# Rebalancing of late weight splits, the last probability split and routing, plus filler matmuls that keep TensorE warm

A Trainium2 kernel in raw Bass, reviewed for correctness before it was run.

## The reference

~~~python
import numpy as np
import jax
import jax.numpy as jnp
def _softmax(x, axis=-1):
    return jax.nn.softmax(x, axis=axis)
def _gelu(x):
    return jax.nn.gelu(x, approximate=True)
def _silu(x):
    return jax.nn.silu(x)
def _sigmoid(x):
    return jax.nn.sigmoid(x)
def _layernorm(x, axis=-1, eps=1e-05):
    m = jnp.mean(x, axis=axis, keepdims=True)
    v = jnp.var(x, axis=axis, keepdims=True)
    return (x - m) / jnp.sqrt(v + eps)
def _scatter_add(tgt, idx, src, axis=0):
    return tgt.at[idx].add(src)
def _segment_sum(src, seg, n):
    return jax.ops.segment_sum(src, seg, n)
kernel_name = 'mk_decoder_postln_d1_seqx_r8_675d49'
def setup_inputs(seed: int=0):
    np.random.seed(seed)
    _w = jnp.asarray
    def _rec_inputs():
        import jax
        import jax.numpy as jnp
        _rk = jax.random.key(seed)
        x = -0.000125 + 0.9999 * jax.random.normal(jax.random.fold_in(_rk, 1), (4, 256, 256), jnp.float32)
        _lenS = 256 - jax.random.randint(jax.random.fold_in(_rk, 7), (4,), 0, max(1, 256 // 4) + 1, jnp.int32)
        _lenS2 = 256 - jax.random.randint(jax.random.fold_in(_rk, 8), (4,), 0, max(1, 256 // 4) + 1, jnp.int32)
        itok_BxS_13_99985 = jax.random.randint(jax.random.fold_in(_rk, 11), (4, 256), 13, 99986, jnp.int32)
        _ctx_2048P = jax.random.normal(jax.random.fold_in(_rk, 12), (4, 16, 256), jnp.float32)
        _ctx_2048c = jax.random.dirichlet(jax.random.fold_in(_rk, 512), 0.3 * jnp.ones((16,), jnp.float32), (4, 256))
        _ctx_2048t = jnp.einsum('bsk,bkd->bsd', _ctx_2048c, _ctx_2048P)
        _ctx_2048t = _ctx_2048t * jax.lax.rsqrt(jnp.mean(jnp.square(_ctx_2048t)) + 1e-12) * 0.953939
        ctx_2048 = 6.82029e-06 + 0.0200006 * (_ctx_2048t + 0.3 * jax.random.normal(jax.random.fold_in(_rk, 612), (4, 256, 256), jnp.float32))
        return (x, itok_BxS_13_99985, ctx_2048)
    x, itok_BxS_13_99985, ctx_2048 = _rec_inputs()
    def _L0_attn_setup():
        import math
        import jax, jax.numpy as jnp
        import numpy as np
        D_MODEL = 256
        NUM_HEADS = 16
        key = jax.random.key(seed)
        k1, k2, k3, k4, k5 = jax.random.split(key, 5)
        s = 1.0 / math.sqrt(D_MODEL)
        return {'in_features': jax.random.normal(k1, (2, 256, D_MODEL), dtype=jnp.float32), 'q_proj': jax.random.normal(k2, (D_MODEL, D_MODEL), dtype=jnp.float32) * s, 'k_proj': jax.random.normal(k3, (D_MODEL, D_MODEL), dtype=jnp.float32) * s, 'v_proj': jax.random.normal(k4, (D_MODEL, D_MODEL), dtype=jnp.float32) * s, 'o_proj': jax.random.normal(k5, (D_MODEL, D_MODEL), dtype=jnp.float32) * s}
    _L0_attn_all = _L0_attn_setup()
    _L0_attn_in = {k: v for k, v in _L0_attn_all.items() if k in ('q_proj', 'k_proj', 'v_proj', 'o_proj')}
    del _L0_attn_all
    def _L0_xattn_setup():
        import jax, jax.numpy as jnp
        import numpy as np
        B, S, D = (4, 512, 256)
        E = 4
        F = 1024 // E
        VOCAB = 12500
        key = jax.random.key(seed)
        k1, k2, k3, k4, k5 = jax.random.split(key, 5)
        hidden_states = jax.random.normal(k1, (B, S, D), dtype=jnp.float32)
        token_ids = jax.random.randint(k2, (B, S), 0, VOCAB, dtype=jnp.int64)
        Wg = jax.random.normal(k3, (E, F, D), dtype=jnp.float32) * 0.02
        Wu = jax.random.normal(k4, (E, F, D), dtype=jnp.float32) * 0.02
        Wd = jax.random.normal(k5, (E, D, F), dtype=jnp.float32) * 0.02
        return {'hidden_states': hidden_states, 'token_ids': token_ids, 'Wg': Wg, 'Wu': Wu, 'Wd': Wd}
    _L0_xattn_all = _L0_xattn_setup()
    _L0_xattn_in = {k: v for k, v in _L0_xattn_all.items() if k in ()}
    del _L0_xattn_all
    def _L0_ffn_setup():
        import jax, jax.numpy as jnp
        import numpy as np
        D_MODEL = 256
        D_FF = 1024
        N_EXPERTS = 4
        B, S = (2, 256)
        key = jax.random.key(seed)
        ks = jax.random.split(key, 6)
        scale = 0.02
        return {'hidden_states': jax.random.normal(ks[0], (B, S, D_MODEL), dtype=jnp.float32), 'Wr': jax.random.normal(ks[1], (D_MODEL, N_EXPERTS), dtype=jnp.float32) * scale, 'br': jnp.zeros((N_EXPERTS,), dtype=jnp.float32), 'Wg': jax.random.normal(ks[2], (N_EXPERTS, D_MODEL, D_FF), dtype=jnp.float32) * scale, 'Wu': jax.random.normal(ks[3], (N_EXPERTS, D_MODEL, D_FF), dtype=jnp.float32) * scale, 'Wd': jax.random.normal(ks[4], (N_EXPERTS, D_FF, D_MODEL), dtype=jnp.float32) * scale}
    _L0_ffn_all = _L0_ffn_setup()
    _L0_ffn_in = {k: v for k, v in _L0_ffn_all.items() if k in ('Wr', 'br', 'Wg', 'Wu', 'Wd')}
    del _L0_ffn_all
    return {'x': x, 'itok_BxS_13_99985': itok_BxS_13_99985, 'ctx_2048': ctx_2048, 'L0_attn_q_proj': _L0_attn_in['q_proj'], 'L0_attn_k_proj': _L0_attn_in['k_proj'], 'L0_attn_v_proj': _L0_attn_in['v_proj'], 'L0_attn_o_proj': _L0_attn_in['o_proj'], 'L0_ffn_Wr': _L0_ffn_in['Wr'], 'L0_ffn_br': _L0_ffn_in['br'], 'L0_ffn_Wg': _L0_ffn_in['Wg'], 'L0_ffn_Wu': _L0_ffn_in['Wu'], 'L0_ffn_Wd': _L0_ffn_in['Wd']}
def reference(x, itok_BxS_13_99985, ctx_2048, L0_attn_q_proj, L0_attn_k_proj, L0_attn_v_proj, L0_attn_o_proj, L0_ffn_Wr, L0_ffn_br, L0_ffn_Wg, L0_ffn_Wu, L0_ffn_Wd):
    import jax
    import jax.numpy as jnp
    def _L0_attn_ref(in_features, q_proj, k_proj, v_proj, o_proj):
        import math
        import jax, jax.numpy as jnp
        import numpy as np
        D_MODEL = 256
        NUM_HEADS = 16
        B, S, D = in_features.shape
        H = NUM_HEADS
        d_k = D // H
        def proj(W):
            return (in_features @ W.T).reshape(B, S, H, d_k).transpose(0, 2, 1, 3)
        Q, K, V = (proj(q_proj), proj(k_proj), proj(v_proj))
        scores = jnp.einsum('bhqd,bhkd->bhqk', Q, K) / math.sqrt(d_k)
        causal = jnp.triu(jnp.ones((S, S), dtype=bool), k=1)
        scores = jnp.where(causal, -jnp.inf, scores)
        attn = jax.nn.softmax(scores, axis=-1)
        out = jnp.einsum('bhqk,bhkd->bhqd', attn, V)
        out = out.transpose(0, 2, 1, 3).reshape(B, S, D)
        return out @ o_proj.T
    def _L0_xattn_ref(hidden_states, token_ids, Wg, Wu, Wd):
        import jax, jax.numpy as jnp
        import numpy as np
        B, S, D = (4, 512, 256)
        E = 4
        F = 1024 // E
        VOCAB = 12500
        tokens_per_expert = VOCAB // E
        tid = jnp.clip(token_ids, 0, VOCAB - 1)
        expert_ids = jnp.minimum(tid // tokens_per_expert, E - 1)
        out = jnp.zeros_like(hidden_states)
        for e in range(E):
            g = jax.nn.silu(jnp.einsum('bsd,fd->bsf', hidden_states, Wg[e]))
            u = jnp.einsum('bsd,fd->bsf', hidden_states, Wu[e])
            y = jnp.einsum('bsf,df->bsd', g * u, Wd[e])
            out = jnp.where((expert_ids == e)[..., None], y, out)
        return out
    def _L0_ffn_ref(hidden_states, Wr, br, Wg, Wu, Wd):
        import jax, jax.numpy as jnp
        import numpy as np
        D_MODEL = 256
        D_FF = 1024
        N_EXPERTS = 4
        B, S = (2, 256)
        b, s, d = hidden_states.shape
        x = hidden_states.reshape(-1, d)
        logits = x @ Wr + br
        probs = jax.nn.softmax(logits, axis=-1)
        top_w, top_idx = jax.lax.top_k(probs, 1)
        g = jnp.einsum('td,edf->tef', x, Wg)
        u = jnp.einsum('td,edf->tef', x, Wu)
        h = jax.nn.silu(g) * u
        y = jnp.einsum('tef,efd->ted', h, Wd)
        sel = jnp.take_along_axis(y, top_idx[:, :, None], axis=1)[:, 0]
        out = sel * top_w
        return out.reshape(b, s, d)
    x = _layernorm(x + _L0_attn_ref(x, L0_attn_q_proj, L0_attn_k_proj, L0_attn_v_proj, L0_attn_o_proj), axis=-1)
    x = _layernorm(x + _L0_xattn_ref(x, itok_BxS_13_99985, ctx_2048, ctx_2048, ctx_2048), axis=-1)
    x = _layernorm(x + _L0_ffn_ref(x, L0_ffn_Wr, L0_ffn_br, L0_ffn_Wg, L0_ffn_Wu, L0_ffn_Wd), axis=-1)
    return x
_drawn_inputs = setup_inputs
def setup_inputs(seed=0):
    import zlib
    import numpy as np
    out = dict(_drawn_inputs(seed))
    spreads = {'L0_ffn_br': (0.0, 0.8)}
    factors = {'L0_ffn_Wr': 5.642, 'L0_ffn_Wg': 4.766, 'L0_ffn_Wu': 4.685, 'L0_ffn_Wd': 4.697}
    for name, (base, spread) in spreads.items():
        noise = np.random.default_rng([zlib.crc32(name.encode()), seed]).standard_normal(out[name].shape)
        drawn = base * np.exp(spread * noise) if base else spread * noise
        out[name] = jnp.asarray(drawn.astype(out[name].dtype))
    for name, factor in factors.items():
        out[name] = (out[name] * factor).astype(out[name].dtype)
    return out
~~~

## The kernel before

This version passed the check below.

Parts that the change does not touch are left out, as marked.

~~~python
from contextlib import ExitStack
import numpy as np
import concourse.bass as bass
import concourse.mybir as mybir
F32, F16, BF16, I32 = mybir.dt.float32, mybir.dt.float16, mybir.dt.bfloat16, mybir.dt.int32
ALU, ACT, AX = mybir.AluOpType, mybir.ActivationFunctionType, mybir.AxisListType
P = 128
B, S, D = 4, 256, 256
H, DK = 16, 16
E, F = 4, 1024
T = B * S
NT = T // P
TB = S // P
NK = D // P
NF = F // P
NS = NT + E - 1
G = 4
NG = H // G
PAIRS = H // 2
VT = 3 * TB
STEPS = B * NG
AHEAD = NG + 1
SLOT = 64
ROW = D + 2
VOCAB_PART = 12500 // E
W_SCALE = 256.0
EPS = 1e-5
NEG = -3.0e38
PAD_TOKEN = 4096.0
NOWHERE = 8192.0
FIRST = 7
PARTS = ((0, FIRST), (FIRST, NS))
NR3 = (E - 1) * T + NS * P
CH = 1024
NCTX = E * NK * D // CH
EW = 2 * NK * F + NF * D
NCH = NCTX + E * EW // CH
RING = 4
LATE = 7
DOWN = 2 * NK * F
def build(nc, x_tok, xT, ids, wqkvT, woT, ctxT, Wr, br, Wf, out):
    ctx = ExitStack()
    with ctx:
        def sb(name, shape, dt):
            return ctx.enter_context(nc.sbuf_tensor(name, shape, dt))
        def sem(name):
            return ctx.enter_context(nc.semaphore(name))
        wf_hi = sb("wf_hi", [P, E * EW], F16)
        wf_lo = sb("wf_lo", [P, E * EW], F16)
        ring = sb("ring", [P, RING * CH], F32)
# ... lines 51 to 100 left out
        ARENA = 71 * 1024
        arena = sb("arena", [P, ARENA // 4], F32)
        at = [0]
        def carve(shape, dt):
            n = int(np.prod(shape))
            size = n * (4 if dt in (F32, I32) else 2)
# ... lines 107 to 117 left out
        QT = [carve([H, S], F16) for _ in range(2)]
        KT = [carve([PAIRS, S], F16) for _ in range(2)]
# ... lines 120 to 138 left out
        XS = carve([NS, ROW], F32)
# ... lines 140 to 150 left out
        ps = ctx.enter_context(nc.psum_tensor("ps", [P, 8, 512], F32))
        def ps16(k, rows=slice(0, P)):
            return ps[rows, k, :].bitcast(F16)
        sorted2 = nc.dram_tensor("sorted2", [NS * P, ROW], F32, kind="Internal").ap()
        sorted3 = nc.dram_tensor("sorted3", [NR3, ROW], F32, kind="Internal").ap()
# ... lines 156 to 170 left out
        oT_rdy, oT_hi, oT_lo, wo_rdy, res1, bn1, mv1, rs1, x1_rdy = (sem(n) for n in (
            "oT_rdy", "oT_hi", "oT_lo", "wo_rdy", "res1", "bn1", "mv1", "rs1", "x1_rdy"))
        link_v, link_g = sem("link_v"), sem("link_g")
        oh_rdy, cnt_rdy, cnt_sb, pos_rdy, tile_rdy = (sem(n) for n in ("oh_rdy", "cnt_rdy", "cnt_sb", "pos_rdy", "tile_rdy"))
        scat2, scat3 = sem("scat2"), sem("scat3")
        scat_out = [sem(f"scat_out{i}") for i in range(2)]
        ld2 = [sem(f"ld2_{i}") for i in range(NS)]
        ld3 = [sem(f"ld3_{i}") for i in range(NS)]
        a2T, a2hi, a2lo, z_rdy, sg2, h2, h2T, h2hi, h2lo, y2, r2, bn2, mv2, rs2, x2_rdy, x2T_rdy, x2T_sb, lg_rdy = (
            sem(n) for n in ("a2T", "a2hi", "a2lo", "z_rdy", "sg2", "h2", "h2T", "h2hi", "h2lo", "y2", "r2", "bn2", "mv2",
                             "rs2", "x2_rdy", "x2T_rdy", "x2T_sb", "lg_rdy"))
        lg_sb, ex_rdy, w_rdy, row_rdy = (sem(n) for n in ("lg_sb", "ex_rdy", "w_rdy", "row_rdy"))
        c_scaled, c_lo_late = sem("c_scaled"), sem("c_lo_late")
        a3T, a3hi, a3lo, gu_a, gu_b, sg3, h3, h3T, h3hi, h3lo, y3, r3, mv3, rs3, f3 = (
            sem(n) for n in ("a3T", "a3hi", "a3lo", "gu_a", "gu_b", "sg3", "h3", "h3T", "h3hi", "h3lo", "y3",
                             "r3", "mv3", "rs3", "f3"))
        def bank_qk(tt):
            return (0, 2, 3, 5)[tt] if tt < 2 * TB else (0, 2)[tt % 2]
        def bank_v(tt):
            return (1, 7, 4, 6)[tt] if tt < 2 * TB else (1, 7)[tt % 2]
        def bank_kT(tt):
            return bank_qk(tt) if tt < 2 * TB else 0
        def bank_qT(tt):
            return bank_v(tt) if tt < 2 * TB else 1
        def chunk_dst(c, hi):
            if c < NCTX:
                return (ctx_hi if hi else ctx_lo)[:, c * CH:(c + 1) * CH]
# ... lines 198 to 206 left out
        ATT_CHUNKS = NCH - LATE - RING
        CTX_AT = 8
        ORDER = list(range(NCTX, NCH))
        ORDER = ORDER[:CTX_AT] + list(range(NCTX)) + ORDER[CTX_AT:]
        def staged(n):
            if n >= NCH - LATE:
                return late[n - (NCH - LATE)], in_late[n - (NCH - LATE)], 16
# ... lines 214 to 217 left out
        def _(sp):
# ... lines 219 to 229 left out
            for scratch, rows in ((sorted2, NS * P), (sorted3, NR3)):
                sp.dma_start(scratch.rearrange("(n p) d -> p n d", p=P),
                             fill[:, :].unsqueeze(1).to_broadcast([P, rows // P, ROW])).then_inc(filled, 16)
            def load(n):
                if n < RING:
                    if n * CH < NK * T:
# ... lines 236 to 238 left out
                elif n >= NCH - LATE:
                    sp.wait_ge(res1, NT)
                else:
                    sp.wait_ge(c_lo, n - RING + 1)
                c = ORDER[n]
                src = (ctxT[:, c * CH:(c + 1) * CH] if c < NCTX else
                       Wf[:, (c - NCTX) * CH:(c - NCTX + 1) * CH])
                dst, arrived, _ = staged(n)
                sp.dma_start(dst, src).then_inc(arrived, 16)
            def max_rows(b):
                sp.wait_ge(mT_done, b + 1)
                for par in range(2):
                    row = par * SLOT + 3 * DK
                    src = par * 2 * PAIRS
                    sp.dma_start(QT[b % 3][row:row + 2, par::2, :],
                                 mT[src:src + 2 * PAIRS, :]).then_inc(m_row, 16)
            max_rows(0)
            n = 0
            for step in range(STEPS):
                if step % NG == NG - 2 and step + 2 < STEPS:
                    max_rows(step // NG + 1)
                while n < min(step + RING, NCH - LATE):
                    load(n)
                    n += 1
            sp.wait_ge(scat2, 16 * NT)
            for i in range(NS):
                sp.dma_start(XS[:, i, :], sorted2[i * P:(i + 1) * P, :]).then_inc(ld2[i], 16)
            while n < NCH:
                load(n)
                n += 1
            sp.wait_ge(row_rdy, 1)
            rows = [sp.value_load(row_i[0:1, i:i + 1], min_val=0, max_val=NR3 - P) for i in range(NS)]
            sp.wait_ge(scat3, 16 * NS)
            for i in range(NS):
                sp.dma_start(XS[:, i, :], sorted3[bass.ds(rows[i], P), :]).then_inc(ld3[i], 16)
        @block.gpsimd
        def _(pool):
# ... lines 276 to 331 left out
            def scatter2(b):
                for j in range(TB):
                    tt = TB * b + j
                    pool.wait_ge(x1_rdy, tt + 1)
                    g.indirect_dma_start(sorted2[:, :], bass.IndirectOffsetOnAxis(ap=pos_i[:, tt:tt + 1], axis=0),
                                         X1[:, tt, :], None, bounds_check=NS * P - 1,
                                         oob_is_err=False).then_inc(scat2, 16)
            for n in range(STEPS):
                b, gr = divmod(n, NG)
                if gr == NG - 1 and b >= 1:
                    pool.wait_ge(mv1, TB * b)
                    inv_std(mv[:, :, 1], TB, rs1)
                pool.wait_ge(exped, 2 * n + 2)
                if n >= 2:
                    pool.wait_ge(av_rdy, n - 1)
                g.tensor_tensor(Pl[n % 2], Pf, Ph[n % 2], ALU.subtract).then_inc(p_lo, 1)
                if gr == 0 and b >= 2:
                    if b == 2:
                        pool.wait_ge(filled, 32)
                        pool.wait_ge(pos_rdy, 1)
                    scatter2(b - 2)
            scatter2(B - 2)
            pool.wait_ge(mv1, NT)
            inv_std(mv[:, :, 1], TB, rs1)
            scatter2(B - 1)
            def late_lo(m):
                pool.wait_ge(c_scaled, m + 1)
                c = ORDER[NCH - LATE + m]
                g.tensor_tensor(chunk_dst(c, False), late[m], chunk_dst(c, True), ALU.subtract).then_inc(c_lo_late, 1)
            for i in range(NS):
                pool.wait_ge(mv2, i + 1)
                link(g.tensor_scalar(veps[:, i % 2:i % 2 + 1], mv[:, i % 2, 1:2], EPS, None, ALU.add))
                g.tensor_tensor(rstd[:, i % 2:i % 2 + 1], veps[:, i % 2:i % 2 + 1], minus_half[:, 0:1],
                                ALU.pow).then_inc(rs2, 1)
                if i % 2 == 0 and i // 2 < LATE:
                    late_lo(i // 2)
            for m in range((NS + 1) // 2, LATE):
                late_lo(m)
            for part, (first, last) in enumerate(PARTS):
                pool.wait_ge(pos_rdy, part + 2)
                pool.wait_ge(w_rdy, part + 1)
                for i in range(first, last):
                    g.indirect_dma_start(sorted3[:, :], bass.IndirectOffsetOnAxis(ap=pos_i[:, i:i + 1], axis=0),
                                         X2[:, i, :], None, bounds_check=NR3 - 1,
                                         oob_is_err=False).then_inc(scat3, 16)
            for i in range(NS):
                pool.wait_ge(mv3, i + 1)
                link(g.tensor_scalar(veps[:, i % 2:i % 2 + 1], mv[:, i % 2, 1:2], EPS, None, ALU.add))
                g.tensor_tensor(rstd[:, i % 2:i % 2 + 1], veps[:, i % 2:i % 2 + 1], minus_half[:, 0:1],
                                ALU.pow).then_inc(rs3, 1)
                pool.wait_ge(f3, i + 1)
                g.indirect_dma_start(out, bass.IndirectOffsetOnAxis(ap=out_i[:, i:i + 1], axis=0),
                                     fin[i % 2], None, bounds_check=T - 1,
                                     oob_is_err=False).then_inc(scat_out[i % 2], 16)
            for i in range(2):
                pool.wait_ge(scat_out[i], 16 * ((NS + 1 - i) // 2))
        @block.scalar
        def _(act):
            a = nc.scalar
            def split_hi(n):
                src, arrived, value = staged(n)
                act.wait_ge(arrived, value)
                if ORDER[n] < NCTX:
                    act.wait_ge(proj_v, NT)
                a.activation(chunk_dst(ORDER[n], True), src, ACT.Copy, scale=W_SCALE).then_inc(c_hi, 1)
            def x_split(b):
                act.wait_ge(in_xT[b], 16)
                a.activation(xTv_hi[:, :, b * S:(b + 1) * S], xT_st[:, :, b * S:(b + 1) * S],
                             ACT.Copy).then_inc(x_hi, 1)
            def proj_hi(tt):
                j = tt % 2
# ... lines 403 to 410 left out
                a.activation(Ks[j][:, :, 0:3:2, :], qk[:, 1].unsqueeze(2).to_broadcast(rep), ACT.Copy,
                             scale=1 / W_SCALE).then_inc(qkv_hi, 1)
                a.activation(Qs[j][:, :, 0:2, :], qk[:, 0].unsqueeze(2).to_broadcast(rep), ACT.Copy,
                             scale=1 / W_SCALE).then_inc(qkv_hi, 1)
                act.wait_ge(proj_v, tt + 1)
                if tt >= VT:
                    act.wait_ge(av_rdy, NG * ((tt - VT) // TB + 1))
                a.activation(Vs[:, tt % VT, :, 0:DK],
                             ps[:, bank_v(tt), 0:D].rearrange("p (h c) -> p h c", h=H), ACT.Copy,
                             scale=1 / W_SCALE).then_inc(qkv_hi, 1)
            def q_odds(tt):
                b, j = divmod(tt, TB)
                act.wait_ge(qT_rdy, tt + 1)
                a.activation(QT[b % 3][SLOT:P, 1::2, j * P:(j + 1) * P],
                             ps16(bank_qT(tt), slice(SLOT, P)).rearrange("p (h t) -> p h t", h=PAIRS),
                             ACT.Copy).then_inc(q_odd, 1)
            x_split(0)
            for k in range(NK):
                act.wait_ge(in_wqkv[k], 16)
                a.activation(wqkv_hi[:, k], wqkv_st[:, k], ACT.Copy, scale=W_SCALE).then_inc(w_hi, 1)
            x_split(1)
            def exps(b, g):
                n = NG * b + g
                act.wait_ge(st_rdy, n + 1)
                if n >= 2:
                    act.wait_ge(av_rdy, n - 1)
                a.activation(Ph[n % 2], ps[:, 3:6, :], ACT.Exp, scale=DK ** -0.5).then_inc(exped, 1)
                if n >= 1:
                    act.wait_ge(p_lo, n)
                a.activation(Pf, ps[:, 3:6, :], ACT.Exp, scale=DK ** -0.5).then_inc(exped, 1)
            def o_hi(b):
                act.wait_ge(oT_rdy, b + 1)
                if b >= 1:
                    act.wait_ge(wo_rdy, TB * b)
                a.activation(OT_hi, ps[:, 7, :].rearrange("p (j k t) -> p j k t", j=TB, k=NK),
                             ACT.Copy).then_inc(oT_hi, 1)
            proj_hi(0)
            proj_hi(1)
# ... lines 449 to 456 left out
            act.wait_ge(in_wo, 16)
            a.activation(wo_hi, wo_st, ACT.Copy, scale=W_SCALE).then_inc(w_hi, 1)
            n = 0
            for step in range(STEPS):
                b, g = divmod(step, NG)
                exps(b, g)
                if b + 2 < B:
# ... lines 464 to 469 left out
                    elif g == 2:
                        q_odds(tt + 1)
                if g == 0 and b >= 1:
                    o_hi(b - 1)
                if step >= 1 and n < ATT_CHUNKS:
                    split_hi(n)
                    n += 1
            o_hi(B - 1)
            def exps_router(part):
                first, last = PARTS[part]
                act.wait_ge(lg_sb, part + 1)
                a.activation(ex[:, first:last, :], lg[:, first:last, :], ACT.Exp).then_inc(ex_rdy, 1)
            while n < NCH - LATE:
                split_hi(n)
                n += 1
            for s in range(NS + 6):
                if s // 2 < LATE:
                    if s % 2 == 0:
                        split_hi(n)
                        n += 1
                    else:
                        act.wait_ge(c_hi, n)
                        a.activation(late[s // 2], late[s // 2], ACT.Copy, scale=W_SCALE).then_inc(c_scaled, 1)
                if s < NS:
                    act.wait_ge(a2T, s + 1)
                    if s >= 2:
                        act.wait_ge(z_rdy, s - 1)
                    a.activation(a_hi[s % 2], ps[:, 0, 0:D].rearrange("p (k t) -> p k t", k=NK),
                                 ACT.Copy).then_inc(a2hi, 1)
                i = s - 1
                if 0 <= i < NS:
                    act.wait_ge(z_rdy, i + 1)
                    if i >= 1:
                        act.wait_ge(h2, i)
                    a.activation(sg[:, 0:D], ps[:, 2, 0:D], ACT.Silu, scale=1 / W_SCALE).then_inc(sg2, 1)
                i = s - 2
                if 0 <= i < NS:
# ... lines 507 to 509 left out
                    a.activation(h_hi[:, 0:NK], ps[:, 3, 0:D].rearrange("p (k t) -> p k t", k=NK),
                                 ACT.Copy).then_inc(h2hi, 1)
                i = s - 5
                if 0 <= i < NS:
                    act.wait_ge(x2T_rdy, i + 1)
                    if i >= 1:
                        act.wait_ge(lg_rdy, i)
                    a.activation(x2T, ps[:, 5, 0:D].rearrange("p (k t) -> p k t", k=NK),
                                 ACT.Copy).then_inc(x2T_sb, 1)
                if s == FIRST + 7:
                    exps_router(0)
            exps_router(1)
            def x_hi3(i):
                act.wait_ge(a3T, i + 1)
                if i >= 2:
                    act.wait_ge(gu_b, i - 1)
                a.activation(a_hi[i % 2], ps[:, 6, 0:D].rearrange("p (k t) -> p k t", k=NK),
                             ACT.Copy).then_inc(a3hi, 1)
            def silu(i, half):
                act.wait_ge((gu_a, gu_b)[half], i + 1)
                if i >= 1:
                    act.wait_ge(h3, 2 * (i - 1) + half + 1)
                a.activation(sg[:, half * 512:(half + 1) * 512], ps[:, 2 * half, :], ACT.Silu,
                             scale=1 / W_SCALE).then_inc(sg3, 1)
            def h_hi3(i):
                act.wait_ge(h3T, i + 1)
                if i >= 1:
                    act.wait_ge(y3, i)
                a.activation(h_hi, ps[:, 4:6, :].rearrange("p c (k t) -> p (c k) t", t=P),
                             ACT.Copy).then_inc(h3hi, 1)
            x_hi3(0)
            for i in range(NS + 1):
# ... lines 542 to 550 left out
        def _(dve):
# ... lines 552 to 557 left out
            def split_lo(n):
                dve.wait_ge(c_hi, n + 1)
                v.scalar_tensor_tensor(out=chunk_dst(ORDER[n], False), in0=staged(n)[0], scalar=W_SCALE,
                                       in1=chunk_dst(ORDER[n], True), op0=ALU.mult,
                                       op1=ALU.subtract).then_inc(c_lo, 1)
            def slot_tiles(which, n):
                link(v.tensor_tensor(over[:, :, :], run[:, :, n - 1:n].to_broadcast([P, E, NT]),
# ... lines 565 to 580 left out
            def slots():
# ... lines 582 to 591 left out
                link(v.reduce_sum(pos[:, 0:NT], where[:, 0:NT, :], AX.X))
                v.tensor_copy(pos_i[:, 0:NT], pos[:, 0:NT]).then_inc(pos_rdy, 1)
            def logits(part):
                r = slice(*PARTS[part])
                n = r.stop - r.start
# ... lines 597 to 603 left out
                v.tensor_tensor(lg[:, r, :], lg[:, r, :], top[:, r].unsqueeze(2).to_broadcast([P, n, E]),
                                ALU.subtract).then_inc(lg_sb, 1)
            def top_expert(part):
                r = slice(*PARTS[part])
                n = r.stop - r.start
                dve.wait_ge(lg_sb, part + 1)
                link(v.tensor_scalar(ohf[:, r, :], lg[:, r, :], 0.0, None, ALU.is_ge))
                link(v.tensor_tensor_scan(where[:, r, :].rearrange("p i e -> p (i e)"),
# ... lines 612 to 615 left out
                v.tensor_tensor(oh[:, r, :], ohf[:, r, :], valid[:, r].unsqueeze(2).to_broadcast([P, n, E]),
                                ALU.mult).then_inc(oh_rdy, 1)
            def top_weight(part):
                r = slice(*PARTS[part])
                dve.wait_ge(ex_rdy, part + 1)
                v.tensor_scalar(off[:, r], valid[:, r], -NOWHERE, NOWHERE, ALU.mult, ALU.add)
                link(v.reduce_sum(top[:, r], ex[:, r, :], AX.X))
                link(v.reciprocal(top[:, r], top[:, r]))
                v.tensor_scalar(X2[:, r, D + 1], top[:, r], 1 / W_SCALE, None, ALU.mult).then_inc(w_rdy, 1)
            def places(part):
                first, last = PARTS[part]
                r, n = slice(first, last), last - first
                dve.wait_ge(cnt_rdy, part + 2)
                dve.wait_ge(scat2, 16 * NT)
                v.tensor_copy(cnt[:, :, r], ps[:, 6, 256:256 + n * E].rearrange("p (i e) -> p e i", e=E))
                link(v.tensor_tensor(cum[:, r, :], ps[:, 6, 0:n * E].rearrange("p (i e) -> p i e", e=E),
# ... lines 632 to 638 left out
                link(v.reduce_sum(pos[:, r], where[:, r, :], AX.X))
                v.tensor_tensor(pos_i[:, r], pos[:, r], off[:, r], ALU.add).then_inc(pos_rdy, 1)
            def tile_rows():
                link(v.tensor_scalar(jump[:, :], nt_e[:, :], float(-P), float(T), ALU.mult, ALU.add))
# ... lines 643 to 652 left out
            v.tensor_tensor(oh[:, 0:NT, :].rearrange("p i e -> p e i"), ge[:, 0:E, :], ge[:, 1:E + 1, :],
                            ALU.subtract).then_inc(oh_rdy, 1)
            def x_low(b):
                dve.wait_ge(x_hi, b + 1)
                t = slice(b * S, (b + 1) * S)
                v.tensor_tensor(xTv_lo[:, :, t], xT_st[:, :, t], xTv_hi[:, :, t], ALU.subtract).then_inc(x_lo, 1)
            x_low(0)
            for k in range(NK):
                dve.wait_ge(w_hi, k + 1)
                v.scalar_tensor_tensor(out=wqkv_lo[:, k], in0=wqkv_st[:, k], scalar=W_SCALE, in1=wqkv_hi[:, k],
                                       op0=ALU.mult, op1=ALU.subtract).then_inc(w_lo, 1)
            counts()
            for q in QT[0:2]:
# ... lines 666 to 670 left out
            def proj_lo(tt):
# ... lines 672 to 674 left out
                for n, (lo, src, hi) in enumerate((
# ... lines 676 to 679 left out
                    v.scalar_tensor_tensor(out=lo, in0=src, scalar=1 / W_SCALE, in1=hi,
                                           op0=ALU.mult, op1=ALU.subtract).then_inc(qkv_lo, 1)
            def stacks(tt):
                b, j = divmod(tt, TB)
# ... lines 684 to 702 left out
            def negate(b):
# ... lines 704 to 708 left out
                v.scalar_tensor_tensor(out=Mn[:, :, 1, :], in0=m, scalar=-1.0, in1=Mn[:, :, 0, :],
                                       op0=ALU.mult, op1=ALU.subtract).then_inc(m_neg, 1)
            def max_T(b):
                dve.wait_ge(mT_rdy, b + 1)
                if b >= 1:
                    dve.wait_ge(m_row, 32 * b)
                v.tensor_copy(mT[0:4 * PAIRS, :], ps16(7, slice(0, 4 * PAIRS))[:, 0:S]).then_inc(mT_done, 1)
            def outputs(b, g):
                n = NG * b + g
# ... lines 718 to 732 left out
            def o_lo(b):
# ... lines 734 to 736 left out
                v.tensor_tensor(OT_lo, ps[:, 7, :].rearrange("p (j k t) -> p j k t", j=TB, k=NK), OT_hi,
                                ALU.subtract).then_inc(oT_lo, 1)
            def residual(b):
                for j in range(TB):
# ... lines 741 to 755 left out
            def norm1(b):
                dve.wait_ge(rs1, b + 1)
                for j in range(TB):
                    tt = TB * b + j
                    dve.wait_ge(mv1, tt + 1)
                    v.tensor_scalar(X1[:, tt, 0:D], X1[:, tt, 0:D], mv[:, j, 0:1], rstd[:, j:j + 1],
                                    ALU.subtract, ALU.mult).then_inc(x1_rdy, 1)
            proj_lo(0)
            proj_lo(1)
# ... lines 765 to 780 left out
            v.scalar_tensor_tensor(out=wo_lo, in0=wo_st, scalar=W_SCALE, in1=wo_hi,
                                   op0=ALU.mult, op1=ALU.subtract).then_inc(w_lo, 1)
            n = 0
            for step in range(STEPS):
# ... lines 785 to 802 left out
                if b >= 1:
                    if g == 0:
                        o_lo(b - 1)
                    elif g == 2:
                        residual(b - 1)
                    elif g == 3:
                        norm1(b - 1)
                if step >= 1 and n < ATT_CHUNKS:
                    split_lo(n)
                    n += 1
                if step == NG - 1:
                    slots()
            outputs(B - 1, NG - 1)
            o_lo(B - 1)
            residual(B - 1)
            norm1(B - 1)
            while n < NCH - LATE:
                split_lo(n)
                n += 1
            inv = 1 / W_SCALE
            for s in range(NS + 6):
                if s < NS:
                    dve.wait_ge(a2hi, s + 1)
                    v.tensor_tensor(a_lo[s % 2], ps[:, 0, 0:D].rearrange("p (k t) -> p k t", k=NK),
                                    a_hi[s % 2], ALU.subtract).then_inc(a2lo, 1)
                j = s - 3
                if 0 <= j < NS:
                    dve.wait_ge(y2, j + 1)
                    if j >= 2:
                        dve.wait_ge(x2_rdy, j - 1)
                    v.scalar_tensor_tensor(out=res[j % 2], in0=ps[:, (4, 7)[j % 2], 0:D], scalar=inv,
# ... lines 834 to 845 left out
                if 0 <= i < NS:
                    dve.wait_ge(h2hi, i + 1)
                    v.tensor_tensor(h_lo[:, 0:NK], ps[:, 3, 0:D].rearrange("p (k t) -> p k t", k=NK),
                                    h_hi[:, 0:NK], ALU.subtract).then_inc(h2lo, 1)
                if 0 <= j < NS:
                    dve.wait_ge(bn2, j + 1)
                    v.bn_aggr(mv[:, j % 2, :], st[:, j % 2, :]).then_inc(mv2, 1)
                i = s - 4
                if 0 <= i < NS:
                    dve.wait_ge(rs2, i + 1)
                    v.tensor_scalar(X2[:, i, 0:D], res[i % 2], mv[:, i % 2, 0:1], rstd[:, i % 2:i % 2 + 1],
                                    ALU.subtract, ALU.mult).then_inc(x2_rdy, 1)
                if s == FIRST + 6:
                    logits(0)
                elif s == FIRST + 7:
                    top_expert(0)
                elif s == FIRST + 8:
                    top_weight(0)
                    places(0)
            logits(1)
            top_expert(1)
            top_weight(1)
            places(1)
            slot_tiles(1, NS)
            tile_rows()
            def x_lo3(i):
                dve.wait_ge(a3hi, i + 1)
                v.tensor_tensor(a_lo[i % 2], ps[:, 6, 0:D].rearrange("p (k t) -> p k t", k=NK),
                                a_hi[i % 2], ALU.subtract).then_inc(a3lo, 1)
            def gated(i, half):
                dve.wait_ge(sg3, 2 * i + half + 1)
# ... lines 877 to 881 left out
            def h_lo3(i):
                dve.wait_ge(h3hi, i + 1)
                v.tensor_tensor(h_lo, ps[:, 4:6, :].rearrange("p c (k t) -> p (c k) t", t=P), h_hi,
                                ALU.subtract).then_inc(h3lo, 1)
            def last_norm(i):
                dve.wait_ge(y3, i + 1)
# ... lines 888 to 892 left out
            def finish(i):
# ... lines 894 to 897 left out
                v.tensor_scalar(fin[i % 2], res[i % 2], mv[:, i % 2, 0:1], rstd[:, i % 2:i % 2 + 1],
                                ALU.subtract, ALU.mult).then_inc(f3, 1)
            x_lo3(0)
            for i in range(NS + 1):
# ... lines 902 to 913 left out
        def _(pe):
            t = nc.tensor
            def count(bank, first, last):
                n = (last - first) * E
                onehot = oh[:, first:last, :].rearrange("p i e -> p (i e)")
                t.matmul(ps[:, bank, 0:n], before[:, :], onehot, start=True, stop=True)
                t.matmul(ps[:, bank, 256:256 + n], ones[:, :], onehot, start=True, stop=True).then_inc(cnt_rdy, 1)
            def three(dst, x_h, x_l, w_h, w_l, nk, start=True):
                for k in range(nk):
                    for m, (xs, ws) in enumerate(((x_h, w_h), (x_h, w_l), (x_l, w_h))):
                        last = t.matmul(dst, xs(k), ws(k), start=(k == 0 and m == 0), stop=(k == nk - 1 and m == 2))
                return last
            pe.wait_ge(const_r, 1)
            pe.wait_ge(oh_rdy, 1)
            count(7, 0, NT)
            def qkv(tt):
                tok = slice(tt * P, (tt + 1) * P)
                xh = lambda k: xTv_hi[:, k, tok]
                xl = lambda k: xTv_lo[:, k, tok]
                three(ps[:, bank_qk(tt), :], xh, xl, lambda k: wqkv_hi[:, k, 0:2 * D],
                      lambda k: wqkv_lo[:, k, 0:2 * D], NK).then_inc(proj_qk, 1)
                if tt >= 2 * TB:
# ... lines 936 to 1000 left out
            def scores_T(b, g):
# ... lines 1002 to 1005 left out
                if n >= 1:
                    pe.wait_ge(exped, 2 * n)
                for bank, kt, qt in ((3, 0, 0), (4, 0, 1), (5, 1, 1)):
                    diag = qt == kt
                    if diag:
                        t.matmul(ps[:, bank, :], identB[:, :], maskT[:, :, :].rearrange("p a k -> p (a k)"),
                                 start=True, stop=False)
                    for i in range(G):
                        h = G * g + i
                        last = t.matmul(ps[:, bank, i * P:(i + 1) * P], k[:, h // 2, kt * P:(kt + 1) * P],
                                        q[:, h, qt * P:(qt + 1) * P], start=not diag,
                                        stop=(not diag) or i == G - 1)
                last.then_inc(st_rdy, 1)
            def values(b, g):
                n = NG * b + g
                pe.wait_ge(p_lo, n + 1)
                if n >= 1:
                    pe.wait_ge(o_read, n)
                w = 2 * DK + 1
                for i in range(G):
                    h = G * g + i
                    for qt, parts in ((0, ((0, 0),)), (1, ((1, 0), (2, 1)))):
                        dst = ps[:, 6, (qt * G + i) * w:(qt * G + i + 1) * w]
                        todo = [(p, c, kt) for c, kt in parts for p in (Ph, Pl)]
                        for m, (p, c, kt) in enumerate(todo):
                            last = t.matmul(dst, p[n % 2][:, c, i * P:(i + 1) * P],
# ... lines 1032 to 1044 left out
            def out_project(b):
                pe.wait_ge(oT_lo, b + 1)
                if b == 0:
                    pe.wait_ge(w_lo, NK + 1)
                pe.wait_ge(mT_done, min(b + 3, B))
                for j in range(TB):
                    last = three(ps[:, 7, j * D:(j + 1) * D], lambda k: OT_hi[:, j, k], lambda k: OT_lo[:, j, k],
                                 lambda k: wo_hi[:, k], lambda k: wo_lo[:, k], NK)
                    last.then_inc(wo_rdy, 1)
            pe.wait_ge(x_lo, 1)
            pe.wait_ge(w_lo, NK)
            qkv(0)
            pe.wait_ge(cnt_sb, 1)
            qkv(1)
            stack_T(0)
            pe.wait_ge(x_lo, 2)
            qkv(2)
            stack_T(1)
            qkv(3)
# ... lines 1064 to 1072 left out
            for step in range(STEPS):
# ... lines 1074 to 1085 left out
                if b + 2 < B:
# ... lines 1087 to 1095 left out
                    elif g == 2:
                        pe.wait_ge(maxed, 2 * (step + AHEAD) + 1)
                        stack_T(tt + 1)
                if b >= 1 and g == 0:
                    out_T(b - 1)
                if b >= 1 and g == 2:
                    out_project(b - 1)
            values(B - 1, NG - 1)
            out_T(B - 1)
            out_project(B - 1)
            pe.wait_ge(tile_rdy, 1)
            experts = [pe.value_load(tile_i[0:1, 0, i:i + 1], min_val=0, max_val=E - 1) for i in range(NS)]
            pe.wait_ge(res1, NT)
            for s in range(NS + 7):
                if s < NS:
                    pe.wait_ge(ld2[s], 16)
                    if s >= 1:
                        pe.wait_ge(a2lo, s)
                    for k in range(NK):
                        last = t.transpose(ps[:, 0, k * P:(k + 1) * P], XS[:, s, k * P:(k + 1) * P], identF[:, :])
                    last.then_inc(a2T, 1)
                i = s - 1
                if 0 <= i < NS:
                    if i == 0:
                        pe.wait_ge(c_lo, CTX_AT + NCTX)
                    expert = experts[i]
                    pe.wait_ge(a2lo, i + 1)
# ... lines 1123 to 1153 left out
                if 0 <= i < NS:
                    if i == 0:
                        pe.wait_ge(in_r, 32)
                    pe.wait_ge(x2T_sb, i + 1)
                    bank, col = (6, i) if i < FIRST else (1, i - FIRST)
                    for k in range(NK):
                        last = t.matmul(ps[:, bank, col * E:(col + 1) * E], x2T[:, k], wr_sb[:, k, :],
                                        start=(k == 0), stop=(k == NK - 1))
                    last.then_inc(lg_rdy, 1)
                if s == FIRST + 8:
                    pe.wait_ge(oh_rdy, 2)
                    count(6, *PARTS[0])
            pe.wait_ge(oh_rdy, 3)
            pe.wait_ge(pos_rdy, 2)
            count(6, *PARTS[1])
            def x_T3(i):
                pe.wait_ge(ld3[i], 16)
                if i >= 1:
                    pe.wait_ge(a3lo, i)
                else:
                    pe.wait_ge(lg_sb, 1)
                for k in range(NK):
# ... lines 1176 to 1190 left out
                                       identF[:, :])
                last.then_inc(h3T, 1)
            def down(i, expert):
                pe.wait_ge(h3lo, i + 1)
                if i >= 1:
                    pe.wait_ge(mv3, i)
                three(ps[:, 7, 0:D], lambda k: h_hi[:, k], lambda k: h_lo[:, k],
                      lambda k: wf_hi[:, bass.ds(expert * EW + DOWN + k * D, D)],
                      lambda k: wf_lo[:, bass.ds(expert * EW + DOWN + k * D, D)], NF).then_inc(y3, 1)
            pe.wait_ge(tile_rdy, 2)
            pe.wait_ge(c_lo, NCH - LATE)
            pe.wait_ge(c_lo_late, LATE)
            x_T3(0)
            before_e = None
            for i in range(NS + 1):
                if i < NS:
                    expert = pe.value_load(tile_i[0:1, 1, i:i + 1], min_val=0, max_val=E - 1)
                    pe.wait_ge(a3lo, i + 1)
                    if i >= 1:
                        pe.wait_ge(h3, 2 * i)
                    gate_up(i, 0, expert)
# ... lines 1212 to 1220 left out
def kernel(x, itok_BxS_13_99985, ctx_2048, L0_attn_q_proj, L0_attn_k_proj, L0_attn_v_proj, L0_attn_o_proj,
# ... lines 1222 to 1246 left out
    args = [nc.dram_tensor(k, a.shape, mybir.dt.from_np(a.dtype), kind="ExternalInput").ap()
            for k, a in arrays.items()]
    out = nc.dram_tensor("out", (T, D), F32, kind="ExternalOutput").ap()
# ... lines 1250 to 1253 left out
~~~

## The change

The change shortens idle stretches around the attention-to-expert and expert-to-FFN handovers. Two of the seven late weight chunks move to the ordinary ACT/DVE split path. The last low-part subtraction of the probabilities is shared between GpSimd and VectorE, and routing of the first seven tiles starts one or two trips earlier. TensorE also runs throwaway matmuls into PSUM bank 6 at the start and just before each scatter finishes, so that its clock is already up when real work arrives.

~~~diff
--- before.py
+++ after.py
@@ -36,8 +36,10 @@
 EW = 2 * NK * F + NF * D
 NCH = NCTX + E * EW // CH
 RING = 4
 LATE = 7
+POOLED = 5
+WARM_START, WARM_GAP = 30, 8
 DOWN = 2 * NK * F
 def build(nc, x_tok, xT, ids, wqkvT, woT, ctxT, Wr, br, Wf, out):
     ctx = ExitStack()
     with ctx:
@@ -179,9 +181,9 @@
         a2T, a2hi, a2lo, z_rdy, sg2, h2, h2T, h2hi, h2lo, y2, r2, bn2, mv2, rs2, x2_rdy, x2T_rdy, x2T_sb, lg_rdy = (
             sem(n) for n in ("a2T", "a2hi", "a2lo", "z_rdy", "sg2", "h2", "h2T", "h2hi", "h2lo", "y2", "r2", "bn2", "mv2",
                              "rs2", "x2_rdy", "x2T_rdy", "x2T_sb", "lg_rdy"))
         lg_sb, ex_rdy, w_rdy, row_rdy = (sem(n) for n in ("lg_sb", "ex_rdy", "w_rdy", "row_rdy"))
-        c_scaled, c_lo_late = sem("c_scaled"), sem("c_lo_late")
+        c_scaled, c_lo_late, p_lo_last = sem("c_scaled"), sem("c_lo_late"), sem("p_lo_last")
         a3T, a3hi, a3lo, gu_a, gu_b, sg3, h3, h3T, h3hi, h3lo, y3, r3, mv3, rs3, f3 = (
             sem(n) for n in ("a3T", "a3hi", "a3lo", "gu_a", "gu_b", "sg3", "h3", "h3T", "h3hi", "h3lo", "y3",
                              "r3", "mv3", "rs3", "f3"))
         def bank_qk(tt):
@@ -259,8 +261,11 @@
                     max_rows(step // NG + 1)
                 while n < min(step + RING, NCH - LATE):
                     load(n)
                     n += 1
+            while n < NCH - POOLED:
+                load(n)
+                n += 1
             sp.wait_ge(scat2, 16 * NT)
             for i in range(NS):
                 sp.dma_start(XS[:, i, :], sorted2[i * P:(i + 1) * P, :]).then_inc(ld2[i], 16)
             while n < NCH:
@@ -343,9 +348,10 @@
                     inv_std(mv[:, :, 1], TB, rs1)
                 pool.wait_ge(exped, 2 * n + 2)
                 if n >= 2:
                     pool.wait_ge(av_rdy, n - 1)
-                g.tensor_tensor(Pl[n % 2], Pf, Ph[n % 2], ALU.subtract).then_inc(p_lo, 1)
+                c = slice(0, 3 if n < STEPS - 1 else 1)
+                g.tensor_tensor(Pl[n % 2][:, c], Pf[:, c], Ph[n % 2][:, c], ALU.subtract).then_inc(p_lo, 1)
                 if gr == 0 and b >= 2:
                     if b == 2:
                         pool.wait_ge(filled, 32)
                         pool.wait_ge(pos_rdy, 1)
@@ -355,26 +361,27 @@
             inv_std(mv[:, :, 1], TB, rs1)
             scatter2(B - 1)
             def late_lo(m):
                 pool.wait_ge(c_scaled, m + 1)
-                c = ORDER[NCH - LATE + m]
-                g.tensor_tensor(chunk_dst(c, False), late[m], chunk_dst(c, True), ALU.subtract).then_inc(c_lo_late, 1)
+                c = ORDER[NCH - POOLED + m]
+                g.tensor_tensor(chunk_dst(c, False), late[LATE - POOLED + m], chunk_dst(c, True),
+                                ALU.subtract).then_inc(c_lo_late, 1)
             for i in range(NS):
                 pool.wait_ge(mv2, i + 1)
                 link(g.tensor_scalar(veps[:, i % 2:i % 2 + 1], mv[:, i % 2, 1:2], EPS, None, ALU.add))
                 g.tensor_tensor(rstd[:, i % 2:i % 2 + 1], veps[:, i % 2:i % 2 + 1], minus_half[:, 0:1],
                                 ALU.pow).then_inc(rs2, 1)
-                if i % 2 == 0 and i // 2 < LATE:
-                    late_lo(i // 2)
-            for m in range((NS + 1) // 2, LATE):
-                late_lo(m)
+                if i % 2 == 0 and 2 <= i < 2 * POOLED:
+                    late_lo(i // 2 - 1)
             for part, (first, last) in enumerate(PARTS):
                 pool.wait_ge(pos_rdy, part + 2)
                 pool.wait_ge(w_rdy, part + 1)
                 for i in range(first, last):
                     g.indirect_dma_start(sorted3[:, :], bass.IndirectOffsetOnAxis(ap=pos_i[:, i:i + 1], axis=0),
                                          X2[:, i, :], None, bounds_check=NR3 - 1,
                                          oob_is_err=False).then_inc(scat3, 16)
+                if part == 0:
+                    late_lo(POOLED - 1)
             for i in range(NS):
                 pool.wait_ge(mv3, i + 1)
                 link(g.tensor_scalar(veps[:, i % 2:i % 2 + 1], mv[:, i % 2, 1:2], EPS, None, ALU.add))
                 g.tensor_tensor(rstd[:, i % 2:i % 2 + 1], veps[:, i % 2:i % 2 + 1], minus_half[:, 0:1],
@@ -478,19 +485,20 @@
             def exps_router(part):
                 first, last = PARTS[part]
                 act.wait_ge(lg_sb, part + 1)
                 a.activation(ex[:, first:last, :], lg[:, first:last, :], ACT.Exp).then_inc(ex_rdy, 1)
-            while n < NCH - LATE:
+            while n < NCH - POOLED:
                 split_hi(n)
                 n += 1
             for s in range(NS + 6):
-                if s // 2 < LATE:
-                    if s % 2 == 0:
+                if 3 <= s < 3 + 2 * POOLED:
+                    if s % 2 == 1:
                         split_hi(n)
                         n += 1
                     else:
+                        src = staged(n - 1)[0]
                         act.wait_ge(c_hi, n)
-                        a.activation(late[s // 2], late[s // 2], ACT.Copy, scale=W_SCALE).then_inc(c_scaled, 1)
+                        a.activation(src, src, ACT.Copy, scale=W_SCALE).then_inc(c_scaled, 1)
                 if s < NS:
                     act.wait_ge(a2T, s + 1)
                     if s >= 2:
                         act.wait_ge(z_rdy, s - 1)
@@ -515,9 +523,9 @@
                     if i >= 1:
                         act.wait_ge(lg_rdy, i)
                     a.activation(x2T, ps[:, 5, 0:D].rearrange("p (k t) -> p k t", k=NK),
                                  ACT.Copy).then_inc(x2T_sb, 1)
-                if s == FIRST + 7:
+                if s == FIRST + 6:
                     exps_router(0)
             exps_router(1)
             def x_hi3(i):
                 act.wait_ge(a3T, i + 1)
@@ -811,17 +819,26 @@
                     split_lo(n)
                     n += 1
                 if step == NG - 1:
                     slots()
+            dve.wait_ge(exped, 2 * STEPS)
+            last = (STEPS - 1) % 2
+            v.tensor_tensor(Pl[last][:, 1:3], Pf[:, 1:3], Ph[last][:, 1:3], ALU.subtract).then_inc(p_lo_last, 1)
             outputs(B - 1, NG - 1)
             o_lo(B - 1)
             residual(B - 1)
             norm1(B - 1)
-            while n < NCH - LATE:
+            while n < NCH - POOLED:
                 split_lo(n)
                 n += 1
             inv = 1 / W_SCALE
             for s in range(NS + 6):
+                if s == FIRST + 6:
+                    logits(0)
+                    top_expert(0)
+                elif s == FIRST + 7:
+                    top_weight(0)
+                    places(0)
                 if s < NS:
                     dve.wait_ge(a2hi, s + 1)
                     v.tensor_tensor(a_lo[s % 2], ps[:, 0, 0:D].rearrange("p (k t) -> p k t", k=NK),
                                     a_hi[s % 2], ALU.subtract).then_inc(a2lo, 1)
@@ -854,15 +871,8 @@
                 if 0 <= i < NS:
                     dve.wait_ge(rs2, i + 1)
                     v.tensor_scalar(X2[:, i, 0:D], res[i % 2], mv[:, i % 2, 0:1], rstd[:, i % 2:i % 2 + 1],
                                     ALU.subtract, ALU.mult).then_inc(x2_rdy, 1)
-                if s == FIRST + 6:
-                    logits(0)
-                elif s == FIRST + 7:
-                    top_expert(0)
-                elif s == FIRST + 8:
-                    top_weight(0)
-                    places(0)
             logits(1)
             top_expert(1)
             top_weight(1)
             places(1)
@@ -922,8 +932,11 @@
                 for k in range(nk):
                     for m, (xs, ws) in enumerate(((x_h, w_h), (x_h, w_l), (x_l, w_h))):
                         last = t.matmul(dst, xs(k), ws(k), start=(k == 0 and m == 0), stop=(k == nk - 1 and m == 2))
                 return last
+            def keep_warm(n, moving):
+                for _ in range(n):
+                    t.matmul(ps[:, 6, 0:moving.shape[-1]], ones[:, :], moving, start=True, stop=True)
             pe.wait_ge(const_r, 1)
             pe.wait_ge(oh_rdy, 1)
             count(7, 0, NT)
             def qkv(tt):
@@ -1018,8 +1031,10 @@
                 last.then_inc(st_rdy, 1)
             def values(b, g):
                 n = NG * b + g
                 pe.wait_ge(p_lo, n + 1)
+                if n == STEPS - 1:
+                    pe.wait_ge(p_lo_last, 1)
                 if n >= 1:
                     pe.wait_ge(o_read, n)
                 w = 2 * DK + 1
                 for i in range(G):
@@ -1050,8 +1065,9 @@
                 for j in range(TB):
                     last = three(ps[:, 7, j * D:(j + 1) * D], lambda k: OT_hi[:, j, k], lambda k: OT_lo[:, j, k],
                                  lambda k: wo_hi[:, k], lambda k: wo_lo[:, k], NK)
                     last.then_inc(wo_rdy, 1)
+            keep_warm(WARM_START, before[:, :])
             pe.wait_ge(x_lo, 1)
             pe.wait_ge(w_lo, NK)
             qkv(0)
             pe.wait_ge(cnt_sb, 1)
@@ -1105,8 +1121,10 @@
             out_project(B - 1)
             pe.wait_ge(tile_rdy, 1)
             experts = [pe.value_load(tile_i[0:1, 0, i:i + 1], min_val=0, max_val=E - 1) for i in range(NS)]
             pe.wait_ge(res1, NT)
+            pe.wait_ge(scat2, 16 * (NT - 1))
+            keep_warm(WARM_GAP, wf_hi[:, 0:512])
             for s in range(NS + 7):
                 if s < NS:
                     pe.wait_ge(ld2[s], 16)
                     if s >= 1:
@@ -1159,9 +1177,9 @@
                     for k in range(NK):
                         last = t.matmul(ps[:, bank, col * E:(col + 1) * E], x2T[:, k], wr_sb[:, k, :],
                                         start=(k == 0), stop=(k == NK - 1))
                     last.then_inc(lg_rdy, 1)
-                if s == FIRST + 8:
+                if s == FIRST + 6:
                     pe.wait_ge(oh_rdy, 2)
                     count(6, *PARTS[0])
             pe.wait_ge(oh_rdy, 3)
             pe.wait_ge(pos_rdy, 2)
@@ -1196,11 +1214,14 @@
                     pe.wait_ge(mv3, i)
                 three(ps[:, 7, 0:D], lambda k: h_hi[:, k], lambda k: h_lo[:, k],
                       lambda k: wf_hi[:, bass.ds(expert * EW + DOWN + k * D, D)],
                       lambda k: wf_lo[:, bass.ds(expert * EW + DOWN + k * D, D)], NF).then_inc(y3, 1)
+            pe.wait_ge(pos_rdy, 3)
+            pe.wait_ge(scat3, 16 * (NS - 1))
+            keep_warm(WARM_GAP, wf_hi[:, 0:512])
             pe.wait_ge(tile_rdy, 2)
-            pe.wait_ge(c_lo, NCH - LATE)
-            pe.wait_ge(c_lo_late, LATE)
+            pe.wait_ge(c_lo, NCH - POOLED)
+            pe.wait_ge(c_lo_late, POOLED)
             x_T3(0)
             before_e = None
             for i in range(NS + 1):
                 if i < NS:
~~~

## The check

The check is the build for the chip, then a run in the instruction-level simulator with its race detector on. The run must end, and the outputs must be finite and agree with the reference within bounds. The ways it can end:

A. it passes
B. a data race: two accesses to the same memory (SBUF, PSUM or DRAM) that nothing orders, a PSUM bank conflict among them
C. a semaphore race: a wait that different increments can meet, or an increment or clear that is not ordered with a wait and can change what the wait sees
D. deadlock or hang: instructions wait on each other for ever, whether the build finds the cycle, the simulator stops, or the run times out
E. NaN or inf turns up in an output or on the way
F. wrong values: finite, but they differ from the reference by more than the check allows
G. a read of memory that was never written or still holds another tile's data, or an access out of bounds
H. the build refuses the kernel: no space, an operand or instruction that the hardware rules do not allow, or a check of the builder such as low-precision accumulation
I. the chip stops the program with an error

## The review, before the run

Constants: NT=8, NS=11, STEPS=16, NCH=26, LATE=7, POOLED=5, FIRST=7.

**Late chunks.** `staged` still switches at chunk 19.
- SP now loads chunks 19 and 20 into `late[0]` and `late[1]` before the `scat2` wait, guarded by `sp.wait_ge(res1, NT)`. By then attention reads on every engine are done. What remains is `X1` for `norm1` and the scatters. The carve lines are hidden, so an overlap of `late` with `X1` cannot be excluded, but the guard names `res1` as the intended condition.
- ACT and DVE each split up to chunk 20, so `c_lo` reaches 21, matching `pe.wait_ge(c_lo, NCH - POOLED)`.
- ACT trips s=3..12 give five split/scale pairs, for chunks 21..25.
- Pool's `late[LATE - POOLED + m]` is `late[2..6]`, which agrees. `late_lo` runs after i=2,4,6,8 and once after part 0, giving five increments for `c_lo_late`. No cycle: `c_scaled` values 1..5 come at ACT s=4..12.

**Split of the last Pl.**
- Pool writes part 0 and DVE writes parts 1:3 of `Pl[1]`.
- DVE waits `exped >= 32`. Values(13), the previous reader of the buffer, is ordered through `av_rdy`.
- PE waits both `p_lo >= 16` and `p_lo_last >= 1`.
- Later reuse of `Pf` follows DVE's `res1`. Safe.

**Routing moved earlier.**
- DVE's s=13 needs the logits of tiles 0..6. On the visible stage offsets, PE can issue these without DVE's s=13 norm.
- PE's `count(6, *PARTS[0])` at s=13 waits `oh_rdy >= 2`, set at the start of DVE s=13, after `logits(0)` has read bank 6.
- ACT's exponentials at s=13 wait only for `lg_sb`, besides earlier PE work.
- `places(0)` at s=14 needs `cnt_rdy >= 2`, set at PE s=13. The second count waits `pos_rdy >= 2`. No cycle found, with some doubt because the PE offsets are hidden.

**Filler matmuls and bank 6.**
- At the start, bank 6 has no reader, and `before` and `ones` are covered by `const_r`.
- At the first gap, `res1 >= NT` follows DVE's last read of bank 6. It also follows DVE's wait on `c_hi` for chunk 2, so `wf_hi[:, 0:512]` is written and ordered.
- At the second gap, `pos_rdy >= 3` follows the reads in `places(1)`.
- Later PE writes to bank 6 are in program order. 512 fp32 columns fit one bank.
- A possible mix of `ones` (dtype hidden) with fp16 `wf_hi` is a small build risk.

**Semaphore waits in front of the fillers.** This place deserves the least trust.
- `pe.wait_ge(scat2, 16 * (NT - 1))` waits for 112 of 128. Eight indirect DMAs raise `scat2` by 16 each, and Pool issues them without waiting for one another.
- In particular, the two of `scatter2(B - 1)` can both be in flight, so 112 can be reached with either one outstanding, or by a mixture of their engines' increments. Nothing orders the eighth DMA's increments after this wait.
- `pe.wait_ge(scat3, 16 * (NS - 1))` has the same shape: 160 of 176, with the four scatters of part 1 issued back to back.
- The Trainium skill's "DMA: Bandwidth & Descriptors" states that completion is not FIFO, and that two DMAs in flight on one semaphore can satisfy an intermediate threshold together.
- All earlier visible waits on these two semaphores are full totals (`16 * NT`, `16 * NS`). Elsewhere the code gives concurrent loads their own semaphores (`ld2[i]`, `ld3[i]`, `in_late`).
- No data hangs on the partial waits, since the fillers read only weights and SP still waits for the full counts. Values should therefore be right, but a detector that checks semaphore waits would object to an ambiguous threshold.

Numerics of the real results are unchanged: the same subtractions run on other engines, and filler sums are discarded.

Chances: A 33%, B 7%, C 48%, D 4%, E 1%, F 1%, G 1%, H 5%, I 0%.

Forecast: C

## The result

The version failed with a semaphore race.

~~~text
SemaphoreRace: PE (I-3540) waits for semaphore $171 scat2 >= 112, which can be met by Pool (I-390) (incremented it to 16), Pool (I-394) (incremented it to 32), Pool (I-414) (incremented it to 48), Pool (I-418) (incremented it to 64), Pool (I-435) (incremented it to 80), Pool (I-439) (incremented it to 96), Pool (I-447) (incremented it to 112) and also by Pool (I-394) (incremented it to 32), Pool (I-414) (incremented it to 48), Pool (I-418) (incremented it to 64), Pool (I-435) (incremented it to 80), Pool (I-439) (incremented it to 96), Pool (I-447) (incremented it to 112), Pool (I-451) (incremented it to 128): on hardware the wait may pass after either.
~~~

## The repair

A later version passed the same check. Against the failing version:

~~~diff
--- before.py
+++ after.py
@@ -32,19 +32,19 @@
 PARTS = ((0, FIRST), (FIRST, NS))
 NR3 = (E - 1) * T + NS * P
 CH = 1024
 NCTX = E * NK * D // CH
 EW = 2 * NK * F + NF * D
 NCH = NCTX + E * EW // CH
 RING = 4
 LATE = 7
 POOLED = 5
-WARM_START, WARM_GAP = 30, 8
+WARM_START, WARM_GAP = 30, 5
 DOWN = 2 * NK * F
 def build(nc, x_tok, xT, ids, wqkvT, woT, ctxT, Wr, br, Wf, out):
     ctx = ExitStack()
     with ctx:
         def sb(name, shape, dt):
             return ctx.enter_context(nc.sbuf_tensor(name, shape, dt))
         def sem(name):
             return ctx.enter_context(nc.semaphore(name))
         wf_hi = sb("wf_hi", [P, E * EW], F16)
@@ -1116,20 +1116,20 @@
                     out_T(b - 1)
                 if b >= 1 and g == 2:
                     out_project(b - 1)
             values(B - 1, NG - 1)
             out_T(B - 1)
             out_project(B - 1)
             pe.wait_ge(tile_rdy, 1)
             experts = [pe.value_load(tile_i[0:1, 0, i:i + 1], min_val=0, max_val=E - 1) for i in range(NS)]
             pe.wait_ge(res1, NT)
-            pe.wait_ge(scat2, 16 * (NT - 1))
-            keep_warm(WARM_GAP, wf_hi[:, 0:512])
+            pe.wait_ge(x1_rdy, NT)
+            keep_warm(2 * WARM_GAP, wf_hi[:, 0:512])
             for s in range(NS + 7):
                 if s < NS:
                     pe.wait_ge(ld2[s], 16)
                     if s >= 1:
                         pe.wait_ge(a2lo, s)
                     for k in range(NK):
                         last = t.transpose(ps[:, 0, k * P:(k + 1) * P], XS[:, s, k * P:(k + 1) * P], identF[:, :])
                     last.then_inc(a2T, 1)
                 i = s - 1
@@ -1210,19 +1210,19 @@
                 last.then_inc(h3T, 1)
             def down(i, expert):
                 pe.wait_ge(h3lo, i + 1)
                 if i >= 1:
                     pe.wait_ge(mv3, i)
                 three(ps[:, 7, 0:D], lambda k: h_hi[:, k], lambda k: h_lo[:, k],
                       lambda k: wf_hi[:, bass.ds(expert * EW + DOWN + k * D, D)],
                       lambda k: wf_lo[:, bass.ds(expert * EW + DOWN + k * D, D)], NF).then_inc(y3, 1)
             pe.wait_ge(pos_rdy, 3)
-            pe.wait_ge(scat3, 16 * (NS - 1))
+            pe.wait_ge(scat3, 16 * NS)
             keep_warm(WARM_GAP, wf_hi[:, 0:512])
             pe.wait_ge(tile_rdy, 2)
             pe.wait_ge(c_lo, NCH - POOLED)
             pe.wait_ge(c_lo_late, POOLED)
             x_T3(0)
             before_e = None
             for i in range(NS + 1):
                 if i < NS:
                     expert = pe.value_load(tile_i[0:1, 1, i:i + 1], min_val=0, max_val=E - 1)
~~~

## Which parts matter

Each of these was run through the same check:

- only the part of the repair at lines 41 to 41 (from `WARM_START, WARM_GAP = 30, 8`) of the failing version: failed with a semaphore race, as before
- only the part of the repair at lines 1125 to 1126 (from `pe.wait_ge(scat2, 16 * (NT - 1))`) of the failing version: failed with a semaphore race, as before
- only the part of the repair at lines 1219 to 1219 (from `pe.wait_ge(scat3, 16 * (NS - 1))`) of the failing version: failed with a semaphore race, as before
- the repair without its part at lines 41 to 41 (from `WARM_START, WARM_GAP = 30, 8`) of the failing version: passed the check
- the repair without its part at lines 1125 to 1126 (from `pe.wait_ge(scat2, 16 * (NT - 1))`) of the failing version: failed with a semaphore race, as before
- the repair without its part at lines 1219 to 1219 (from `pe.wait_ge(scat3, 16 * (NS - 1))`) of the failing version: failed with a semaphore race, as before

## Why

The fault is in two waits that the change adds on PE in front of filler matmuls: `pe.wait_ge(scat2, 16 * (NT - 1))` and `pe.wait_ge(scat3, 16 * (NS - 1))`. Each asks for one DMA fewer than the total, on a semaphore raised by several DMAs that nothing orders among themselves.

For `scat2`, NT = 8, so the threshold is 112 and the total is 128. The increments come from `scatter2(b)`, which issues TB = 2 indirect DMAs per call, each ending in `.then_inc(scat2, 16)`. Pool calls it for b = 0 and 1 inside its step loop and for b = 2 and 3 after it.

Before each DMA, Pool waits for `x1_rdy`. No printed line of Pool waits for `scat2`. Issue order is therefore fixed, but completion order is not.

The tool's message lists eight Pool instructions, I-390 to I-451, matching these eight DMAs in program order. Seven completions make 7 × 16 = 112. One set that meets the wait is I-390 to I-447, with I-451 outstanding. The other is I-394 to I-451, with I-390, the very first scatter, outstanding. The wait can pass after either set, and that is the reported race. A threshold of 128 would have no such choice, because only all eight DMAs reach it.

The `scat3` wait has the same form. NS = 11, so it asks for 160 of 176, and Pool issues the eleven scatters without waiting for `scat3` between them.

The runs of parts settle which lines matter:
- Repairing only lines 1125 to 1126 still fails with a semaphore race. The partial `scat2` wait is gone there, so by the code the remaining race is the one on `scat3`. The message of that run is not printed.
- Repairing only line 1219 also still fails, with the `scat2` wait in place.
- The repair without its part at line 41 passes. `WARM_GAP = 5` has nothing to do with the fault.

Both waits must therefore be repaired, and these two parts together are enough.

Line 1125 becomes `pe.wait_ge(x1_rdy, NT)`. In the printed code `x1_rdy` is raised only by DVE in `norm1`, one step per tile, in program order, and NT is its total. Line 1219 becomes `pe.wait_ge(scat3, 16 * NS)`, the full total.

Both are cures. Each wait now has exactly one set of increments that can meet it. The price is timing. The first fillers are now tied to the end of normalisation rather than to the scatters, and the second fillers start only after every `sorted3` scatter has landed. The filler count `keep_warm(2 * WARM_GAP, ...)` sits in the same repaired part and was not tried apart. It touches no semaphore, so by the code it plays no role in the race.

The evidence does not settle whether `pe.wait_ge(scat2, 16 * NT)` would also pass (not run), or whether dropping both partial waits would (not run). The waits on `res1` and `pos_rdy`, which already guard bank 6, would remain in that case.

## On a chip

The early pass can happen on trn2: the Trainium skill's "DMA: Bandwidth & Descriptors" says an intermediate count shared by DMAs in flight does not tell which of them have landed. By the code it would not spoil results here: the fillers read only `ones` and `wf_hi`, their sums are discarded, `res1` and `pos_rdy` guard bank 6, and SP still waits for 128 and 176 before it loads the sorted rows. Only the moment at which the fillers run would vary.

## The review in hindsight

The review forecast C and named the right lines. The deciding step was to set the threshold against the total, "112 of 128", and to note that Pool issues the DMAs "without waiting for one another". It flagged `scat3` at 160 of 176 as the same shape, and the runs of parts confirm that this second wait fails on its own. It also saw that every earlier visible wait on these two semaphores is a full total.

It separated the two questions correctly: no data hangs on the partial waits, yet the threshold is ambiguous.

The review's examples were narrower than its argument, which already covered all eight DMAs. It stressed "the two of `scatter2(B - 1)`" and, for `scat3`, "the four scatters of part 1". The tool pairs the last scatter with I-390, the first of all. The absence of any printed `scat2` wait on Pool makes every one of the eight a candidate, not only the neighbours of the last.

## What to carry to other kernels

When a change adds a wait on a semaphore raised by several DMAs, compare the threshold with the total of all the increments that may be in flight or landed when the wait is reached. A value short of that total is ambiguous unless the later DMAs are issued only after the completion of the earlier ones has been waited for (the wait on `x1_rdy` here does not order them), because issue order on one queue does not fix completion order. This holds even for a wait that only times throwaway work and guards no data. Wait for the full total, or, where nothing behind the wait needs the DMAs to have landed, for a signal that one compute engine raises in program order, and look for every copy of the pattern, since here each of the two waits failed the check alone.
